# A change to a kernel

A Trainium2 kernel in raw Bass. Each change is traced through the code before it is run; then its result is given, and at the end why.

## The inputs

From the reference program:

~~~python
kernel_name = 'mk_gnn_resnorm_d4_gnn_r32_96f92c'
~~~

The reference program's inputs, by name, type and shape:

~~~text
x: float32 [50000, 128]
src: int32 [25000]
dst: int32 [25000]
edge_attr_128: float32 [25000, 128]
L0_gnn_W: float32 [128, 128]
L0_gnn_b: float32 [128]
L0_gnn_gamma: float32 [128]
L0_gnn_beta: float32 [128]
L1_gnn_weight: float32 [128, 128]
L1_gnn_bias: float32 [128]
L2_gnn_Wq: float32 [128, 128]
L2_gnn_bq: float32 [128]
L2_gnn_Wk: float32 [128, 128]
L2_gnn_bk: float32 [128]
L2_gnn_Wv: float32 [128, 128]
L2_gnn_bv: float32 [128]
L2_gnn_Wo: float32 [128, 128]
L2_gnn_bo: float32 [128]
L2_gnn_Wc: float32 [128, 8]
L2_gnn_bc: float32 [8]
L2_gnn_W1: float32 [128, 512]
L2_gnn_b1: float32 [512]
L2_gnn_W2: float32 [512, 128]
L2_gnn_b2: float32 [128]
L2_gnn_g1: float32 [128]
L2_gnn_be1: float32 [128]
L2_gnn_g2: float32 [128]
L2_gnn_be2: float32 [128]
L3_gnn_W: float32 [128, 128]
L3_gnn_b: float32 [128]
L3_gnn_alpha: float32 []
L3_gnn_gamma: float32 [128]
L3_gnn_beta: float32 [128]
~~~

## The kernel

This version passes the check below. Parts that the changes do not touch are left out, as marked.

~~~python
from contextlib import ExitStack
import concourse.bass as bass
from concourse import mybir
F32 = mybir.dt.float32
BF16 = mybir.dt.bfloat16
FP16 = mybir.dt.float16
I32 = mybir.dt.int32
ALU = mybir.AluOpType
ACT = mybir.ActivationFunctionType
AX = mybir.AxisListType
P = 128
D = 128
N = 50000
E = 25000
NH = 8
HD = D // NH
T = 200
EP = T * P
SC = 4
RE = P - 2
ET = T * RE
TB = 100
GT = 4
EG = T // GT
NJ = 8
NG = N // (P * NJ)
TAILP = (N - NG * P * NJ) // NJ
NCOL = (NG + 1) * NJ
# ... lines 29 to 32 left out
def after(n, k=1):
    return n * k + k
class Ctx:
    def __init__(self, nc, stack):
        self.nc, self.stack = nc, stack
        self.sems = []
        self.dram = {}
    def sb(self, stack, name, shape, dt=F32):
        return stack.enter_context(self.nc.sbuf_tensor(name, shape, dt))
    def ps(self, stack, name, shape, dt=F32):
        return stack.enter_context(self.nc.psum_tensor(name, shape, dt))
    def sem(self, stack, name):
        return stack.enter_context(self.nc.semaphore(name))
def clear_semaphores(nc, sems):
    with nc.Block() as block:
        @block.gpsimd
        def _(pool):
            for s in sems:
                pool.sem_clear(s)
def ids_phase(k):
    nc = k.nc
    with ExitStack() as st:
        rows = k.sb(st, "ids_rows_i", [TB, 2, 2, P], I32)
        rows_f = k.sb(st, "ids_rows_f", [TB, 2, 2, P])
        low = k.sb(st, "ids_low_i", [TB, 2, 2, P], I32)
        low_f = k.sb(st, "ids_low_f", [TB, 2, 2, P])
# ... lines 59 to 65 left out
        turned = k.sem(st, "ids_turned")
        stored = k.sem(st, "ids_stored")
        with nc.Block() as block:
            @block.sync
            def _(sp):
                sp.wait_ge(padded, 1)
                full = (E // P - TB)
                for a, ids in enumerate((k.src, k.dst)):
                    sp.dma_start(rows[:, a, 0, :], ids[0:TB * P].rearrange("(r e) -> r e", e=P)).then_inc(loaded, 16)
                    sp.dma_start(rows[0:full, a, 1, :],
                                 ids[TB * P:(TB + full) * P].rearrange("(r e) -> r e", e=P)).then_inc(loaded, 16)
                    sp.dma_start(rows[full:full + 1, a, 1, 0:E - (TB + full) * P],
                                 ids[(TB + full) * P:E].rearrange("(r e) -> r e", r=1)).then_inc(loaded, 16)
# ... lines 79 to 87 stand in the diff
                nc.vector.memset(rows[:, :, :, :], PAD_ID).then_inc(padded, 1)
                dve.wait_ge(loaded, 96)
                nc.vector.tensor_copy(rows_f[:, :, :, :], rows[:, :, :, :]).then_inc(step, 1)
                nc.vector.tensor_scalar(low[:, :, :, :], rows[:, :, :, :], 3, 127, ALU.arith_shift_right,
                                        ALU.bitwise_and).then_inc(step, 1)
                dve.wait_ge(step, 2)
                nc.vector.tensor_copy(low_f[:, :, :, :], low[:, :, :, :]).then_inc(step, 1)
                dve.wait_ge(turned, 1)
                nc.vector.tensor_copy(k.id_col[:, 0, :, :], pt[:, :, 0, 0:T]).then_inc(step, 1)
                nc.vector.tensor_copy(cols_i[:, :, :], pt[:, :, 0, 0:T]).then_inc(step, 1)
                nc.vector.tensor_copy(k.low_col[:, :, :], pt[:, :, 1, 0:T]).then_inc(step, 1)
# ... lines 99 to 108 left out
            def _(pe):
                pe.wait_ge(step, 3)
                for a in range(2):
                    for b in range(2):
                        nc.tensor.transpose(pt[:, a, 0, b * TB:(b + 1) * TB], rows_f[:, a, b, :], k.ident[0:TB, 0:TB])
                        last = nc.tensor.transpose(pt[:, a, 1, b * TB:(b + 1) * TB], low_f[:, a, b, :],
                                                   k.ident[0:TB, 0:TB])
                last.then_inc(turned, 1)
        k.done = [padded, loaded, step, turned, stored]
        clear_semaphores(nc, k.done)
def constants_phase(k):
    nc = k.nc
    with ExitStack() as st:
# ... lines 122 to 126 left out
        with nc.Block() as block:
            @block.gpsimd
            def _(pool):
                nc.gpsimd.iota(it[:, :], pattern=[[1, P]], base=0, channel_multiplier=0).then_inc(made, 1)
                nc.gpsimd.iota(ih[:, :], pattern=[[1, NCOL]], base=0, channel_multiplier=0).then_inc(made, 1)
                nc.gpsimd.iota(ip[:, :], pattern=[[0, 1]], base=0, channel_multiplier=1).then_inc(made, 1)
            @block.vector
            def _(dve):
                nc.vector.memset(k.ones[:, :], 1.0).then_inc(step, 1)
                nc.vector.memset(k.ones_bias[:, :], 1.0)
                nc.vector.memset(k.zeros[:, :], 0.0).then_inc(step, 1)
                nc.vector.memset(k.eps[:, :], EPS).then_inc(step, 1)
                dve.wait_ge(made, 3)
                nc.vector.tensor_copy(k.iota_row16[:, :], it[:, :])
                nc.vector.tensor_copy(k.iota_high16[:, :], ih[:, :])
                nc.vector.tensor_copy(k.iota_row[:, :], it[:, :]).then_inc(step, 1)
                nc.vector.tensor_copy(k.iota_high[:, :], ih[:, :]).then_inc(step, 1)
                nc.vector.tensor_copy(k.iota_part[:, :], ip[:, :]).then_inc(step, 1)
# ... lines 145 to 150 stand in the diff
                                        ALU.is_lt).then_inc(step, 1)
                nc.vector.tensor_scalar(k.last_part[:, :], k.iota_part[:, :], float(P - 1), None,
# ... lines 153 to 159 stand in the diff
        hot_high = k.sb(st, "cnt_hot_high", [P, 2, 2, NCOL], FP16)
        scan = k.sb(st, "cnt_scan", [P, NCOL])
        count = k.sb(st, "cnt_count", [P, NCOL])
        root = k.sb(st, "cnt_root", [P, NCOL])
        one_col = k.sb(st, "cnt_one", [P, NCOL])
        table = [k.ps(st, f"cnt_table{a}", [P, 512]) for a in range(2)]
        base = k.ps(st, "cnt_base", [P, 512])
        hot = k.sem(st, "cnt_hot")
        used = k.sem(st, "cnt_used")
# ... lines 169 to 174 stand in the diff
            def _(sp):
                for table, rows in fills:
                    with sp.Fori(0, NG) as n:
# ... lines 178 to 183 stand in the diff
                    for u in range(2):
                        n = i * 2 + u
                        dve.wait_ge(used, after(n))
                        for a in range(2):
                            nc.vector.tensor_scalar(hot_low[:, u, a, :], k.iota_row16[:, :],
                                                    k.low_col[:, a, bass.ds(n, 1)], None, ALU.is_equal)
                            nc.vector.tensor_scalar(hot_high[:, u, a, :], k.iota_high16[:, :],
                                                    k.high_col[:, a, bass.ds(n, 1)], None,
                                                    ALU.is_equal).then_inc(hot, 1)
                nc.vector.memset(one_col[:, :], 1.0).then_inc(step, 1)
                dve.wait_ge(used, T + 2)
                nc.vector.tensor_copy(count[:, :], table[0][:, 0:NCOL]).then_inc(step, 1)
                nc.vector.tensor_scalar(k.degree[:, :], table[1][:, 0:NCOL], 1.0, None, ALU.add).then_inc(step, 1)
# ... lines 197 to 209 left out
            def _(act):
                act.wait_ge(step, 3)
                nc.scalar.activation(root[:, :], k.degree[:, :], ACT.Sqrt).then_inc(rooted, 1)
            @block.tensor
            def _(pe):
                for a in range(2):
                    nc.tensor.matmul(table[a][:, 0:NCOL], k.zeros[:, 0:P], k.zeros[:, 0:NCOL], start=True, stop=False,
                                     skip_group_check=True)
                pe.sem_inc(used, 2)
                with pe.Fori(0, T // 2) as i:
                    for u in range(2):
                        n = i * 2 + u
                        pe.wait_ge(hot, after(n, 2))
                        for a in range(2):
                            mm = nc.tensor.matmul(table[a][:, 0:NCOL], hot_low[:, u, a, :], hot_high[:, u, a, :],
                                                  start=False, stop=False, skip_group_check=True)
                        mm.then_inc(used, 1)
                pe.wait_ge(step, 4)
                nc.tensor.matmul(base[:, 0:1], k.before[:, :], scan[:, NCOL - 1:NCOL], start=True,
                                 stop=True).then_inc(based, 1)
        clear_semaphores(nc, [hot, used, step, based, rooted, filled])
# ... lines 231 to 287 stand in the diff
                nc.vector.memset(load4[:, :, 3], 0)
                nc.vector.tensor_copy(load4[:, :, 2], eid[:, :])
# ... lines 290 to 384 stand in the diff
    with ExitStack() as st:
        row4 = k.sb(st, tag + "_row4", [TB, 2, P, 4], I32)
        row3 = k.sb(st, tag + "_row3", [TB, 2, 3, P])
# ... lines 388 to 390 left out
        same = k.sb(st, tag + "_same", [P, T])
        pt = k.ps(st, tag + "_pt", [P, 4, 512])
        s = {x: k.sem(st, f"{tag}_{x}") for x in ("loaded", "stored", "step", "turned", "shifted")}
        with nc.Block() as block:
# ... lines 395 to 440 left out
            def _(pe):
                if sorted_:
                    pe.wait_ge(s["step"], 4)
                    for c in range(3):
                        for b in range(2):
                            last = nc.tensor.transpose(pt[:, c, b * TB:(b + 1) * TB], row3[:, b, c, :],
# ... lines 447 to 449 left out
                    pe.sem_inc(s["turned"], 1)
                pe.wait_ge(s["shifted"], 16)
                for b in range(2):
                    last = nc.tensor.transpose(pt[:, 3, b * TB:(b + 1) * TB], nxt[:, b, :], k.ident[0:TB, 0:TB])
                last.then_inc(s["turned"], 1)
        clear_semaphores(nc, list(s.values()))
SS = 3
def segment_sum_phase(k, order, table, width, index, dest, tag, weigh, project=None, bias=None,
                      beside=None):
    nc = k.nc
    with ExitStack() as st:
        rows = k.sb(st, tag + "_rows", [P, SS, GT, width])
        row_b = k.sb(st, tag + "_row_b", [P, 2, GT, P])
        same = k.sb(st, tag + "_same", [P, 2, GT, P])
        cross = k.sb(st, tag + "_cross", [P, 2, GT, P])
        vals = k.sb(st, tag + "_vals", [P, 2, GT, D]) if weigh else None
        sums = k.sb(st, tag + "_sums", [P, SS, GT, D])
        acc = [k.ps(st, f"{tag}_acc{j}", [P, 512]) for j in range(GT)]
# ... lines 468 to 478 left out
        in0, out0 = list(k.gather_base), list(k.scatter_base)
# ... lines 480 to 482 left out
        sems = list(s.values())
        def landed(g):
            return in0[g % SS] + (g // SS + 1) * 16 * GT
        def stored(g):
            return out0[g % SS] + (g // SS + 1) * 16 * GT
# ... lines 488 to 598 left out
                def turn(g):
                    pe.wait_ge(s["copied"], (g + 1) * GT)
                    if g >= 2:
                        pe.wait_ge(s["turned_copied"], g - 1)
                    for j in range(GT):
                        mm = nc.tensor.transpose(pt[g % 2][:, j, :], sums[:, g % SS, j, :], k.ident[:, :])
                    mm.then_inc(s["turned"], 1)
# ... lines 606 to 624 left out
    def __init__(self, id_row, id_col, prev_col, last_idx, payload=None, eid=None):
        self.id_row, self.id_col, self.prev_col, self.last_idx = id_row, id_col, prev_col, last_idx
# ... lines 627 to 629 left out
        self.eng, self.sem, self.steps = eng, sem, steps
# ... lines 631 to 656 left out
def node_rows(table, n, p, width=D):
# ... lines 658 to 662 left out
    def __init__(self, k, st, tag, weight, bias=None, cols=NJ, out=None, spare=None):
# ... lines 664 to 668 left out
        self.turned = k.sem(st, tag + "_turned")
        self.copied = k.sem(st, tag + "_copied")
        self.made = k.sem(st, tag + "_made")
        self.free = k.sem(st, tag + "_free")
        self.sems = [self.turned, self.copied, self.made, self.free]
    def turn(self, pe, n, p, rows):
        pe.wait_ge(self.copied, n + 1)
        for j in range(self.cols):
            mm = self.k.nc.tensor.transpose(self.turned_ps[j // 4][:, j % 4, 0:p], rows[0:p, j, :],
                                            self.k.ident[0:p, 0:p])
        mm.then_inc(self.turned, 1)
# ... lines 680 to 699 left out
    def __init__(self, k, st, tag, cols=NJ, eps=EPS, factor=1.0, slots=2):
        self.k, self.cols, self.eps, self.factor = k, cols, eps, factor
        self.stats = k.sb(st, tag + "_stats", [P, slots, cols, 6])
        self.mean, self.gap, self.var, self.root, self.scale, self.shift = (
            k.sb(st, f"{tag}_{x}", [P, slots, cols]) for x in ("mean", "gap", "var", "root", "scale", "shift"))
# ... lines 705 to 711 left out
        self.sems = [self.seen, self.rooted, self.scaled, self.shifted, self.steps, self.set]
# ... lines 713 to 759 left out
        self.agg = k.sb(st, tag + "_agg", [P, 2, NJ, D])
# ... lines 761 to 767 left out
        self.sems = self.ready + [self.free, self.scaled, self.owned, self.made, self.used]
# ... lines 769 to 800 left out
        acc = k.ps(st, "mom_acc", [P, 512])
# ... lines 802 to 809 left out
            def _(sp):
                sp.dma_start(w[:, :], k.a["L0_gnn_W"]).then_inc(s["wloaded"], 16)
                sp.dma_start(gb[:, 0, :], k.a["L0_gnn_gamma"].partition_broadcast(P)).then_inc(s["wloaded"], 16)
                sp.dma_start(gb[:, 1, :], k.a["L0_gnn_beta"].partition_broadcast(P)).then_inc(s["wloaded"], 16)
                staggered(sp, (lambda *g: prop.load(sp, *g), 0))
            @block.gpsimd
            def _(pool):
                staggered(pool, (lambda *g: prop.scale(pool, *g), 0))
# ... lines 818 to 850 left out
            def _(act):
                act.wait_ge(s["pstep"], 4)
                nc.scalar.activation(work[:, 0, :], vb[:, 0:D], ACT.Sqrt, bias=k.eps[:, 0:1]).then_inc(s["astep"], 1)
# ... lines 854 to 859 left out
                def add(n, i, u, p):
                    pe.wait_ge(prop.made, n + 1)
                    for j in range(NJ):
                        mm = nc.tensor.matmul(acc[:, 0:D + 1], prop.y[0:p, u, j, 0:D], prop.y[0:p, u, j, :],
                                              start=False, stop=False, skip_group_check=True)
                    mm.then_inc(prop.used, 1)
                staggered(pe, (add, 0))
                pe.wait_ge(prop.used, NG + 3)
                pe.sem_inc(s["summed"], 1)
# ... lines 869 to 885 left out
            def _(sp):
                for dst, src in names:
                    sp.dma_start(dst, src).then_inc(got, 16)
                sp.wait_ge(got, 16 * len(names))
        clear_semaphores(nc, [got])
def split_biases(k, st, tag, biases, parts=None):
# ... lines 892 to 894 left out
    parts = parts or [k.sb(st, f"{tag}_parts{m}", [P, 4, w], BF16) for m, w in enumerate(widths)]
# ... lines 896 to 957 left out
            def _(pool):
                staggered(pool, (lambda *g: prop.scale(pool, *g), 0))
# ... lines 960 to 1043 left out
        self.id_col = k.sb(st, "w_id", [P, T])
        self.own, self.far, self.last = (k.sb(st, "w_" + x, [P, T], I32) for x in ("own", "far", "last"))
# ... lines 1046 to 1059 left out
        order = k.sb(st, "wo_order", [TB, 2, 2, T])
# ... lines 1061 to 1066 left out
            def _(sp):
                for rows, first in ((row4, 0), (next4, 1)):
                    sp.dma_start(rows[:, :, :, :], k.sorted4[first:first + ET, :]
                                 .rearrange("(b r e) c -> r b e c", b=2, e=RE)).then_inc(s["loaded"], 16)
# ... lines 1071 to 1086 left out
                v.tensor_copy(row3[:, :, 2, 0:RE], next4[:, :, :, 0]).then_inc(s["rows"], 1)
# ... lines 1088 to 1139 left out
RT = 2 * GT
RU = T // RT
RF = 3
def pipeline(units, *stages):
    for m in range(units + max(lag for _, lag in stages)):
        for stage, lag in stages:
            if 0 <= m - lag < units:
                stage(m - lag)
# ... lines 1148 to 1150 left out
        def sb(name, shape, dt=F32):
            return k.sb(st, "ro_" + name, shape, dt)
# ... lines 1153 to 1163 left out
        acc = [k.ps(st, f"ro_acc{u}", [P, RT, D]) for u in range(2)]
# ... lines 1165 to 1173 left out
        sems = list(s.values())
        in0, out0 = list(k.gather_base), list(k.scatter_base)
# ... lines 1176 to 1181 left out
        own, sent = y, far
# ... lines 1183 to 1371 left out
                def send(n):
                    g, u, w = (steps - 1) * RU + n, n % RF, n % 2
                    dve.wait_ge(s["inverse"], g + 1)
                    if n >= RF:
                        dve.wait_ge(s[f"put{u}"], out0[u] + n // RF * 16 * RT)
                    v.tensor_tensor(by_head(sent[real, u, :, :]), by_head(y[real, w, :, :]),
                                    per_head(inv[real, w, :], RE), ALU.mult).then_inc(s["sent"], 1)
# ... lines 1379 to 1429 left out
                def weigh(step):
                    def stage(n):
                        g, w = (step - 1) * RU + n, n % 2
                        act.wait_ge(s["scored"], g + 1)
                        act.wait_ge(s["valued"], RU + g - 1)
                        nc.scalar.activation(weight[real, w, :], score[real, w, :], ACT.Exp).then_inc(s["weighed"], 1)
                    return stage
# ... lines 1437 to 1487 left out
CE = CT * P
Q = NH * CH
# ... lines 1490 to 1502 left out
        ps = k.ps(st, "aw_ps", [P, 512])
# ... lines 1504 to 1524 left out
            def _(pe):
                nc.tensor.matmul(ps[0:3, 0:3 * D], be1[:, :], w[:, :, :].rearrange("p i d -> p (i d)"), start=True,
                                 stop=True).then_inc(s["made"], 1)
# ... lines 1528 to 1534 left out
        rows = k.sb(st, "sc_rows", [P, SC, C, 2 * D])
# ... lines 1536 to 1606 left out
                def add(g, i, u, p):
                    q = g % SC
                    dve.wait_ge(k.gathered[q], in0[q] + (g // SC + 1) * 32 * GT)
                    nc.vector.tensor_tensor(xin[:, u, :, :], rows[:, q, :, 0:D], rows[:, q, :, D:2 * D],
                                            ALU.add).then_inc(s["added"], 1)
                    dve.wait_ge(s["added"], g + 1)
                    norm.statistics(dve, g, u, P, xin[:, u, :, :])
# ... lines 1614 to 1636 left out
                def values(g, i, u, p):
                    act.wait_ge(s["made"], g + 2)
                    act.wait_ge(s["scored"], g + 1)
                    nc.scalar.activation(query[:, :, :], out_ps[0][:, :, :], ACT.Copy).then_inc(s["query"], 1)
                    act.wait_ge(s[f"value_put{u}"], i * 16 + 16)
                    nc.scalar.activation(value[:, u, :, :], out_ps[2][:, :, :], ACT.Copy).then_inc(s["value"], 1)
                act.sem_inc(s["copied"], 1)
# ... lines 1644 to 1682 left out
        def sb(name, shape, dt=F32):
            return k.sb(st, "sm_" + name, shape, dt)
        packed = sb("packed", [P, CT, Q])
        ids = sb("ids", [Q, CE + 2])
# ... lines 1687 to 1693 left out
        row = sb("row", [1, 6, Q])
# ... lines 1695 to 1731 left out
                    v.tensor_copy(score[:, kt * P:(kt + 1) * P], t_ps[0:Q, kt % 4, :]).then_inc(s["copied"], 1)
# ... lines 1733 to 1810 left out
            def _(act):
                act.wait_ge(s["step"], softmax_phase.shifted)
                nc.scalar.activation(p[:, :], score[:, :], ACT.Exp).then_inc(s["exp"], 1)
# ... lines 1814 to 1840 left out
        def sb(name, shape):
            return k.sb(st, "si_" + name, shape)
# ... lines 1843 to 1849 left out
        self.sems = list(self.s.values()) + self.norm.sems
# ... lines 1851 to 1855 left out
        s, sp, u = self.s, self.k.nc.sync, n % 2
# ... lines 1857 to 1863 left out
        s, sp, u = self.s, self.k.nc.sync, n % 2
# ... lines 1865 to 1915 left out
TL = 3
# ... lines 1917 to 1921 left out
        def sb(name, shape):
            return k.sb(st, "tf_" + name, shape)
# ... lines 1924 to 1926 left out
        x2, msum, rest = (sb(x, [P, TL, NJ, D]) for x in ("x2", "msum", "rest"))
# ... lines 1928 to 2071 left out
        clear_semaphores(nc, [x for norm in norms for x in norm.sems] + list(s.values()))
def mean_layer_phase(k, out):
    nc = k.nc
    a = k.a
    with ExitStack() as st:
        def sb(name, shape):
            return k.sb(st, "ml_" + name, shape)
# ... lines 2079 to 2082 left out
        x3, agg, y, z, shifted, scaled, total, res = (sb(x, [P, 2, NJ, D]) for x in
                                               ("x3", "agg", "y", "z", "shifted", "scaled", "total", "res"))
# ... lines 2085 to 2108 left out
            def _(act):
                nc.scalar.activation(mix[:, 1:2], mix[:, 0:1], ACT.Exp, scale=-1.0).then_inc(s["w_exp"], 1)
            @block.tensor
            def _(pe):
                nc.tensor.transpose(w_ps[:, 0:D], w[:, :], k.ident[:, :]).then_inc(s["w_turned"], 1)
        conv = Linear(k, st, "ml_conv", w_t[:, :], split_biases(k, st, "ml_bias", [bias[:, :]])[0])
        with nc.Block() as block:
# ... lines 2116 to 2132 left out
                def add(n, i, u, p):
                    paced(pool, k, s[f"ready{u}"], i * 32 + 32)
                    nc.gpsimd.tensor_tensor(agg[0:p, u, :, :], agg[0:p, u, :, :], x3[0:p, u, :, :],
                                            ALU.add).then_inc(s["summed"], 1)
# ... lines 2137 to 2149 left out
            def _(dve):
# ... lines 2151 to 2154 left out
                dve.sem_inc(s["added"], 2)
# ... lines 2156 to 2176 left out
                def last(n, i, u, p):
# ... lines 2178 to 2187 left out
            def _(act):
                act.sem_inc(conv.copied, 1)
                act.sem_inc(s["res_made"], 2)
                def finish(n, i, u, p):
                    act.wait_ge(s[f"stored{u}"], i * 16 + 16)
# ... lines 2193 to 2197 left out
            def _(pe):
                pe.sem_inc(conv.made, 1)
                def turn(n, i, u, p):
                    pe.wait_ge(s["y_made"], n + 1)
                    conv.turn(pe, n, p, y[:, u, :, :])
                staggered(pe, (turn, 0), (lambda n, i, u, p: conv.product(pe, n, p), 0))
        clear_semaphores(nc, [x for norm in norms for x in norm.sems] + conv.sems + list(s.values()))
ROUTING_STEPS = 4
def build(nc, a, out):
    k = Ctx(nc, None)
    k.a = a
# ... lines 2209 to 2220 stand in the diff
        k.layer1 = nc.dram_tensor("layer1", (N, 2 * D), F32, kind="Internal").ap()
        k.layer1_halves = k.layer1.rearrange("n (c d) -> (n c) d", c=2)
        k.masks = nc.dram_tensor("masks", (RU, P, RT * RE), F32, kind="Internal").ap()
        k.far = nc.dram_tensor("far", (RU, P, RT * D), F32, kind="Internal").ap()
        k.both = nc.dram_tensor("both", (RU, P, RT * D), F32, kind="Internal").ap()
        k.values = nc.dram_tensor("values", (EP, D + NH), F32, kind="Internal").ap()
        k.msum = nc.dram_tensor("msum", (N, D), F32, kind="Internal").ap()
        k.x3 = nc.dram_tensor("x3", (N, D), F32, kind="Internal").ap()
        k.x2 = nc.dram_tensor("x2", (N, D), F32, kind="Internal").ap()
        k.rest = nc.dram_tensor("rest", (N, D), F32, kind="Internal").ap()
# ... lines 2231 to 2237 left out
        k.zeros = k.sb(st, "zeros", [P, NJ * D])
        k.eps = k.sb(st, "eps", [P, 1])
        k.iota_row = k.sb(st, "iota_row", [P, P])
        k.iota_high = k.sb(st, "iota_high", [P, NCOL])
        k.iota_row16 = k.sb(st, "iota_row16", [P, P], FP16)
# ... lines 2243 to 2248 stand in the diff
        k.id_col = k.sb(st, "id_col", [P, 1, 2, T])
        k.node_idx = k.sb(st, "node_idx", [P, 2, T], I32)
        k.low_col = k.sb(st, "low_col", [P, 2, T])
        k.high_col = k.sb(st, "high_col", [P, 2, T])
        k.degree = k.sb(st, "degree", [P, NCOL])
        k.dinv = k.sb(st, "dinv", [P, NCOL])
        k.dinv2 = k.sb(st, "dinv2", [P, NCOL])
        k.start = k.sb(st, "start", [P, NCOL])
        k.dinv_src = k.sb(st, "dinv_src", [P, T])
        by_dst = Order(k.dst_row, k.id_col[:, 0, 1, :], k.sb(st, "d_prev", [P, T]), k.sb(st, "d_last", [P, T], I32))
        by_src = Order(k.sorted_row, k.sb(st, "s_id", [P, T]), k.sb(st, "s_prev", [P, T]),
                       k.sb(st, "s_last", [P, T], I32), k.sorted4, k.sb(st, "s_eid", [P, T], I32))
        constants_phase(k)
# ... lines 2262 to 2276 stand in the diff
            k.vals = k.sb(routing, "vals", [P, T, D])
            k.end_mask = k.sb(routing, "end_mask", [P, T, 2])
            k.handed = k.sb(routing, "handed", [TB, 2, 2, T])
# ... lines 2280 to 2315 left out
~~~

## The check

Each version is built for the chip and then run in the instruction-level simulator with its race detector on. The run must end, and the outputs must be finite and agree with the reference within bounds. A version can fail by a data race, a semaphore race, a deadlock, NaN or inf, wrong values, a read of memory that it has not written, or a refusal by the build. The simulator fills memory that was never written with NaN and refuses most reads of bytes that still belong to an earlier tile.

## Change 1, to the kernel above

~~~diff
--- before.py
+++ after.py
@@ -79,9 +79,8 @@
                 sp.wait_ge(step, 3)
                 for a, row in enumerate((k.src_row, k.dst_row)):
                     sp.dma_start(row[0:EP].rearrange("(b r e) -> r b e", b=2, e=P), rows_f[:, a]).then_inc(stored, 16)
-                sp.dma_start(k.low_row[0:EP].rearrange("(b r e) -> r b e", b=2, e=P), low_f[:, 0]).then_inc(stored, 16)
                 sp.dma_start(k.dst_row[EP:EP + 1].rearrange("(r e) -> r e", r=1), minus[:, :]).then_inc(stored, 16)
-                sp.wait_ge(stored, 64)
+                sp.wait_ge(stored, 48)
             @block.vector
             def _(dve):
                 nc.vector.memset(minus[:, :], -1.0)
@@ -145,6 +144,7 @@
                 dve.wait_ge(step, 6)
                 nc.vector.tensor_scalar(k.ident[:, :], k.iota_row[:, :], k.iota_part[:, 0:1], None,
                                         ALU.is_equal).then_inc(step, 1)
+                nc.vector.tensor_scalar(k.ident16[:, :], k.iota_row[:, :], k.iota_part[:, 0:1], None, ALU.is_equal)
                 nc.vector.tensor_scalar(k.before[:, :], k.iota_row[:, :], k.iota_part[:, 0:1], None,
                                         ALU.is_gt).then_inc(step, 1)
                 nc.vector.tensor_scalar(k.earlier[:, :], k.iota_row[:, :], k.iota_part[:, 0:1], None,
@@ -153,7 +153,8 @@
                                         ALU.is_equal).then_inc(step, 1)
                 dve.wait_ge(step, 10)
         clear_semaphores(nc, [made, step])
-def count_phase(k, fills):
+EARLY = 32
+def count_phase(k, fills, rows):
     nc = k.nc
     with ExitStack() as st:
         hot_low = k.sb(st, "cnt_hot_low", [P, 2, 2, P], FP16)
@@ -169,6 +170,9 @@
         step = k.sem(st, "cnt_step")
         based = k.sem(st, "cnt_based")
         filled = k.sem(st, "cnt_filled")
+        in0 = list(k.gather_base)
+        for u in range(SC):
+            k.gather_base[u] += EARLY // SC * 16 * GT
         rooted = k.sem(st, "cnt_rooted")
         with nc.Block() as block:
             @block.sync
@@ -178,6 +182,17 @@
                         sp.dma_start(node_rows(table, n, P), rows[:, :, :]).then_inc(filled, 16)
                     sp.dma_start(node_rows(table, NG, TAILP), rows[0:TAILP, :, :]).then_inc(filled, 16)
                 sp.wait_ge(filled, 16 * (NG + 1) * len(fills))
+            @block.gpsimd
+            def _(pool):
+                for g in range(EARLY + SC):
+                    if g >= SC:
+                        pool.wait_ge(k.gathered[g % SC], in0[g % SC] + g // SC * 16 * GT)
+                    if g < EARLY:
+                        for t in range(g * GT, (g + 1) * GT):
+                            nc.gpsimd.indirect_dma_start(
+                                out=rows[:, t, :], out_offset=None, in_=k.x,
+                                in_offset=bass.IndirectOffsetOnAxis(ap=k.node_idx[:, 0, t:t + 1], axis=0))\
+                                .then_inc(k.gathered[g % SC], 16)
             @block.vector
             def _(dve):
                 with dve.Fori(0, T // 2) as i:
@@ -231,57 +246,96 @@
 def paced(eng, k, sem, value):
     eng.wait_ge(sem, value)
     eng.sem_inc(k.paces, 1)
-def rank_phase(k):
+LS = 4
+US = 3
+def rank_and_sum_phase(k, order, rows):
     nc = k.nc
     with ExitStack() as st:
-        row_b = k.sb(st, "rank_row_b", [P, 2, 2, GT * P])
-        hot_low = k.sb(st, "rank_hot_low", [P, 2, P], FP16)
-        hot_high = k.sb(st, "rank_hot_high", [P, 2, NCOL], FP16)
+        src_b = k.sb(st, "rank_src_b", [P, 2, GT * P])
+        dst_b = k.sb(st, "rank_dst_b", [P, 2, GT, P])
+        hot_low = k.sb(st, "rank_hot_low", [P, 4, P], FP16)
+        hot_high = k.sb(st, "rank_hot_high", [P, 4, NCOL], FP16)
         low_hot = k.sb(st, "rank_low_hot", [P, 2, P])
-        twin = k.sb(st, "rank_twin", [P, 2, P])
+        twin = k.sb(st, "rank_twin", [P, 4, P])
         table_sb = k.sb(st, "rank_table_sb", [P, 2, NCOL])
         picked = k.sb(st, "rank_picked", [P, 2, 2, NCOL])
-        parts = k.sb(st, "rank_parts", [P, 2, 2])
-        ids_s = k.sb(st, "rank_ids_s", [P, 2 * GT])
-        dinv_s = k.sb(st, "rank_dinv_s", [P, 2 * GT])
+        parts = k.sb(st, "rank_parts", [P, 4, 2])
         eid = k.sb(st, "rank_eid", [P, T], I32)
         load4 = k.sb(st, "rank_payload", [P, T, 4], I32)
-        rank = k.sb(st, "rank_rank", [P, 2 * GT], I32)
-        load_s = k.sb(st, "rank_payload_slot", [P, 2 * GT, 4], I32)
+        rank = k.sb(st, "rank_rank", [P, T], I32)
+        same = k.sb(st, "rank_same", [P, 2, GT, P])
+        cross = k.sb(st, "rank_cross", [P, 2, GT, P])
+        sums = k.sb(st, "rank_sums", [P, US, GT, D])
         table = k.ps(st, "rank_table", [P, 512])
         look = [k.ps(st, f"rank_look{b}", [P, 2, 512]) for b in range(2)]
-        names = ["numbered", "filled", "row_ready0", "row_ready1", "row_free", "hot", "marked", "copied", "added",
-                 "looked", "look_free", "ids", "twins", "picks", "ranked", "slot_free0", "slot_free1"]
+        turned = k.ps(st, "rank_turned", [P, 4, P])
+        acc = [k.ps(st, f"rank_acc{b}", [P, 512]) for b in range(2)]
+        names = ["numbered", "filled", "src_ready0", "src_ready1", "dst_ready0", "dst_ready1", "low_made", "high_made",
+                 "twinned", "turned", "low_copied", "table_copied", "added", "looked", "rank_picked", "dinv_picked",
+                 "ranked", "weighed", "masked", "summed", "copied"]
         s = {x: k.sem(st, "rank_" + x) for x in names}
-        out0 = list(k.scatter_base)
-        for u in range(2):
-            k.scatter_base[u] += (EG // 2) * 16 * GT
-        sems = list(s.values())
-        s.update(sent0=k.scattered[0], sent1=k.scattered[1])
+        in0, out0 = list(k.gather_base), list(k.scatter_base)
+        for g in range(EARLY, EG):
+            k.gather_base[g % SC] += 16 * GT
+        for g in range(EG):
+            k.scatter_base[g % US] += 16 * GT
+            k.scatter_base[RF + g % 2] += 16 * GT
+        def landed(g):
+            return in0[g % SC] + (g - EARLY) // SC * 16 * GT + 16 * GT
+        def stored(g):
+            return out0[g % US] + g // US * 16 * GT + 16 * GT
+        def sent(g):
+            return out0[RF + g % 2] + g // 2 * 16 * GT + 16 * GT
         with nc.Block() as block:
             @block.sync
             def _(sp):
-                with sp.Fori(0, EG // 2) as i:
-                    for u in range(2):
-                        g = i * 2 + u
-                        sp.wait_ge(s["row_free"], after(g))
-                        for a, row in enumerate((k.low_row, k.src_row)):
-                            sp.dma_start(row_b[:, u, a, :],
-                                         row[bass.ds(g * (GT * P), GT * P)].partition_broadcast(P))\
-                              .then_inc(s[f"row_ready{u}"], 16)
+                def load_src(g):
+                    if g >= 2:
+                        sp.wait_ge(s["twinned"], (g - 1) * GT)
+                    sp.dma_start(src_b[:, g % 2, :], k.src_row[g * (GT * P):(g + 1) * (GT * P)].partition_broadcast(P))\
+                      .then_inc(s[f"src_ready{g % 2}"], 16)
+                def load_dst(g):
+                    if g >= 2:
+                        sp.wait_ge(s["masked"], g - 1)
+                    sp.dma_start(dst_b[:, g % 2, :, :].rearrange("p t e -> p (t e)"),
+                                 order.id_row[g * (GT * P):(g + 1) * (GT * P)].partition_broadcast(P))\
+                      .then_inc(s[f"dst_ready{g % 2}"], 16)
+                pipeline(EG, (load_src, 0), (load_dst, 0))
             @block.gpsimd
             def _(pool):
                 nc.gpsimd.iota(eid[:, :], pattern=[[P, T]], base=0, channel_multiplier=1).then_inc(s["numbered"], 1)
-                with pool.Fori(0, EG // 2) as i:
-                    for u in range(2):
-                        paced(pool, k, s["ranked"], after(i * 2 + u, GT) + 2)
-                        for j in range(GT):
-                            q = u * GT + j
-                            nc.gpsimd.indirect_dma_start(
-                                out=k.sorted4[:, :], out_offset=bass.IndirectOffsetOnAxis(ap=rank[:, q:q + 1], axis=0),
-                                in_=load_s[:, q, :], in_offset=None).then_inc(s[f"sent{u}"], 16)
-                        pool.wait_ge(s[f"sent{u}"], i * (16 * GT) + (out0[u] + 16 * GT))
-                        pool.sem_inc(s[f"slot_free{u}"], 1)
+                def gather(g):
+                    if g >= EARLY + SC:
+                        pool.wait_ge(k.gathered[g % SC], landed(g - SC))
+                    for t in range(g * GT, (g + 1) * GT):
+                        nc.gpsimd.indirect_dma_start(
+                            out=rows[:, t, :], out_offset=None, in_=k.x,
+                            in_offset=bass.IndirectOffsetOnAxis(ap=k.node_idx[:, 0, t:t + 1], axis=0))\
+                            .then_inc(k.gathered[g % SC], 16)
+                def send(g):
+                    pool.wait_ge(s["ranked"], (g + 1) * GT)
+                    if g >= 2:
+                        pool.wait_ge(k.scattered[RF + g % 2], sent(g - 2))
+                    for t in range(g * GT, (g + 1) * GT):
+                        nc.gpsimd.indirect_dma_start(
+                            out=k.sorted4[:, :], out_offset=bass.IndirectOffsetOnAxis(ap=rank[:, t:t + 1], axis=0),
+                            in_=load4[:, t, :], in_offset=None).then_inc(k.scattered[RF + g % 2], 16)
+                def scatter(g):
+                    pool.wait_ge(s["copied"], (g + 1) * GT)
+                    for j in range(GT):
+                        t = g * GT + j
+                        nc.gpsimd.indirect_dma_start(
+                            out=k.agg, out_offset=bass.IndirectOffsetOnAxis(ap=order.last_idx[:, t:t + 1], axis=0),
+                            in_=sums[:, g % US, j, :], in_offset=None, bounds_check=N - 1, oob_is_err=False)\
+                            .then_inc(k.scattered[g % US], 16)
+                def late_gather(m):
+                    if m % 2 == 0 and EARLY + m // 2 < EG:
+                        gather(EARLY + m // 2)
+                pipeline(EG, (late_gather, 0), (scatter, 1), (send, 0))
+                for g in range(EG - US, EG):
+                    pool.wait_ge(k.scattered[g % US], stored(g))
+                for g in range(EG - 2, EG):
+                    pool.wait_ge(k.scattered[RF + g % 2], sent(g))
             @block.vector
             def _(dve):
                 dve.wait_ge(s["numbered"], 1)
@@ -290,95 +344,118 @@
                 for a in range(2):
                     nc.vector.tensor_copy(load4[:, :, a], k.id_col[:, 0, a, :]).then_inc(s["filled"], 1)
                 dve.wait_ge(s["filled"], 2)
-                dve.sem_inc(s["row_free"], 2)
-                dve.sem_inc(s["look_free"], 2)
-                dve.sem_inc(s["ranked"], 2)
-                def one_hots(i, u, j):
-                    n = i * (2 * GT) + u * GT + j
-                    b = j % 2
-                    dve.wait_ge(s["added"], n + 1)
-                    dve.wait_ge(s["look_free"], n + 1)
-                    nc.vector.tensor_scalar(hot_low[:, b, :], k.iota_row16[:, :], k.low_col[:, 0, bass.ds(n, 1)],
-                                            None, ALU.is_equal)
-                    nc.vector.tensor_scalar(hot_high[:, b, :], k.iota_high16[:, :], k.high_col[:, 0, bass.ds(n, 1)],
-                                            None, ALU.is_equal).then_inc(s["hot"], 1)
+                def hots(n):
+                    b = n % 4
+                    if n >= 4:
+                        dve.wait_ge(s["added"], n - 2)
+                        dve.wait_ge(s["dinv_picked"], n - 3)
+                    nc.vector.tensor_scalar(hot_low[:, b, :], k.iota_row16[:, :], k.low_col[:, 0, n:n + 1], None,
+                                            ALU.is_equal).then_inc(s["low_made"], 1)
+                    nc.vector.tensor_scalar(hot_high[:, b, :], k.iota_high16[:, :], k.high_col[:, 0, n:n + 1], None,
+                                            ALU.is_equal).then_inc(s["high_made"], 1)
+                def twins(n):
+                    u, j = n // GT % 2, n % GT
                     if j == 0:
-                        dve.wait_ge(s[f"row_ready{u}"], i * 32 + 32)
-                        nc.vector.tensor_copy(ids_s[:, u * GT:(u + 1) * GT],
-                                              k.id_col[:, 0, 0, bass.ds(n, GT)]).then_inc(s["ids"], 1)
-                        dve.wait_ge(s["ids"], i * 2 + u + 1)
+                        dve.wait_ge(s[f"src_ready{u}"], n // (2 * GT) * 16 + 16)
+                    nc.vector.scalar_tensor_tensor(twin[:, n % 4, :], src_b[:, u, j * P:(j + 1) * P], k.id_col[:, 0, 0, n:n + 1],
+                                                   k.earlier[:, :], ALU.is_equal, ALU.mult,
+                                                   accum_out=parts[:, n % 4, 0:1]).then_inc(s["twinned"], 1)
+                def ranks(n):
+                    dve.wait_ge(s["twinned"], n + 1)
+                    dve.wait_ge(s["rank_picked"], n + 1)
+                    nc.vector.tensor_tensor(rank[:, n:n + 1], parts[:, n % 4, 0:1], parts[:, n % 4, 1:2],
+                                            ALU.add).then_inc(s["ranked"], 1)
+                def picks(n):
+                    b = n % 2
                     dve.wait_ge(s["looked"], n + 1)
-                    nc.vector.tensor_scalar(low_hot[:, b, :], row_b[:, u, 0, j * P:(j + 1) * P],
-                                            k.iota_part[:, 0:1], None, ALU.is_equal).then_inc(s["marked"], 1)
-                    dve.wait_ge(s["ranked"], n + 1)
-                    nc.vector.scalar_tensor_tensor(
-                        twin[:, b, :], row_b[:, u, 1, j * P:(j + 1) * P], ids_s[:, u * GT + j:u * GT + j + 1],
-                        k.earlier[:, :], ALU.is_equal, ALU.mult,
-                        accum_out=parts[:, b, 0:1]).then_inc(s["twins"], 1)
-                    if j == GT - 1:
-                        dve.wait_ge(s["twins"], n + 1)
-                        dve.sem_inc(s["row_free"], 1)
-                def read_back(i, u, j):
-                    n = i * (2 * GT) + u * GT + j
-                    b = j % 2
-                    q = u * GT + j
-                    dve.wait_ge(s["looked"], n + 3)
-                    nc.vector.tensor_tensor_reduce(picked[:, b, 0, :], look[b][:, 0, 0:NCOL], hot_high[:, b, :], 1.0, 0.0,
-                                                   ALU.mult, ALU.add, parts[:, b, 1:2]).then_inc(s["picks"], 1)
-                    nc.vector.tensor_tensor_reduce(picked[:, b, 1, :], look[b][:, 1, 0:NCOL], hot_high[:, b, :], 1.0, 0.0,
-                                                   ALU.mult, ALU.add, dinv_s[:, q:q + 1])\
-                        .then_inc(s["look_free"], 1)
-                    if j == 0:
-                        dve.wait_ge(s[f"slot_free{u}"], i + 1)
-                    dve.wait_ge(s["picks"], n + 1)
-                    dve.wait_ge(s["twins"], n + 1)
-                    if j == GT - 1:
-                        dve.wait_ge(s["look_free"], n + 3)
-                        nc.vector.tensor_copy(k.dinv_src[:, bass.ds(n - (GT - 1), GT)],
-                                              dinv_s[:, u * GT:(u + 1) * GT])
-                    nc.vector.tensor_copy(load_s[:, q, :], load4[:, bass.ds(n, 1), :])
-                    nc.vector.tensor_tensor(rank[:, q:q + 1], parts[:, b, 0:1], parts[:, b, 1:2],
-                                            ALU.add).then_inc(s["ranked"], 1)
-                dve.sem_inc(s["slot_free0"], 1)
-                dve.sem_inc(s["slot_free1"], 1)
-                def tiles(i, last):
-                    for q in range(2 * GT):
-                        if q < 2 * GT - 1:
-                            one_hots(i, (q + 1) // GT, (q + 1) % GT)
-                        elif not last:
-                            one_hots(i + 1, 0, 0)
-                        read_back(i, q // GT, q % GT)
-                one_hots(0, 0, 0)
-                with dve.Fori(0, EG // 2 - 1) as i:
-                    tiles(i, False)
-                tiles(EG // 2 - 1, True)
+                    dve.wait_ge(s["high_made"], n + 1)
+                    nc.vector.tensor_tensor_reduce(picked[:, b, 0, :], look[b][:, 0, 0:NCOL], hot_high[:, n % 4, :], 1.0, 0.0,
+                                                   ALU.mult, ALU.add, parts[:, n % 4, 1:2])\
+                        .then_inc(s["rank_picked"], 1)
+                    nc.vector.tensor_tensor_reduce(picked[:, b, 1, :], look[b][:, 1, 0:NCOL], hot_high[:, n % 4, :], 1.0, 0.0,
+                                                   ALU.mult, ALU.add, k.dinv_src[:, n:n + 1])\
+                        .then_inc(s["dinv_picked"], 1)
+                def masks(n):
+                    if n % GT:
+                        return
+                    g, u = n // GT, n // GT % 2
+                    if g >= 2:
+                        dve.wait_ge(s["summed"], (g - 1) * GT)
+                    dve.wait_ge(s[f"dst_ready{u}"], g // 2 * 16 + 16)
+                    own, prev = (c[:, g * GT:g * GT + GT].unsqueeze(2).broadcast_to([P, GT, P])
+                                 for c in (order.id_col, order.prev_col))
+                    nc.vector.tensor_tensor(same[:, u, :, :], dst_b[:, u, :, :], own, ALU.is_equal)
+                    nc.vector.tensor_tensor(cross[:, u, :, :], dst_b[:, u, :, :], prev,
+                                            ALU.is_equal).then_inc(s["masked"], 1)
+                pipeline(T, (hots, 0), (twins, 0), (ranks, 2), (picks, 1), (masks, 2))
             @block.scalar
             def _(act):
-                with act.Fori(0, T // 2) as i:
-                    for b in range(2):
-                        n = i * 2 + b
-                        act.wait_ge(s["added"], n + 2)
-                        nc.scalar.activation(table_sb[:, b, :], table[:, 0:NCOL], ACT.Copy).then_inc(s["copied"], 1)
+                def copy_table(n):
+                    act.wait_ge(s["added"], n + 1)
+                    if n >= 2:
+                        act.wait_ge(s["looked"], n - 1)
+                    nc.scalar.activation(table_sb[:, n % 2, :], table[:, 0:NCOL], ACT.Copy)\
+                        .then_inc(s["table_copied"], 1)
+                def copy_low(n):
+                    act.wait_ge(s["turned"], n + 1)
+                    if n >= 2:
+                        act.wait_ge(s["looked"], n - 1)
+                    nc.scalar.activation(low_hot[:, n % 2, :], turned[:, n % 4, :], ACT.Copy)\
+                        .then_inc(s["low_copied"], 1)
+                def copy_sums(n):
+                    g = n // GT
+                    if g >= US:
+                        act.wait_ge(k.scattered[g % US], stored(g - US))
+                    act.wait_ge(s["summed"], n + 1)
+                    nc.scalar.activation(sums[:, g % US, n % GT, :], acc[n % 2][:, 0:D], ACT.Copy)\
+                        .then_inc(s["copied"], 1)
+                def weigh(n):
+                    g = n // GT
+                    if g >= EARLY:
+                        act.wait_ge(k.gathered[g % SC], landed(g))
+                    act.wait_ge(s["dinv_picked"], n + 1)
+                    nc.scalar.activation(rows[:, n, :], rows[:, n, :], ACT.Copy, scale=k.dinv_src[:, n:n + 1])\
+                        .then_inc(s["weighed"], 1)
+                pipeline(T, (copy_table, 0), (copy_low, 0), (copy_sums, LS), (weigh, LS - 1))
             @block.tensor
             def _(pe):
-                pe.sem_inc(s["looked"], 2)
-                pe.sem_inc(s["added"], 1)
                 nc.tensor.matmul(table[:, 0:NCOL], k.ident[:, :], k.start[:, :], start=True, stop=False,
                                  skip_group_check=True).then_inc(s["added"], 1)
-                with pe.Fori(0, T // 2) as i:
-                    for b in range(2):
-                        n = i * 2 + b
-                        pe.wait_ge(s["hot"], n + 1)
-                        pe.wait_ge(s["copied"], n + 1)
-                        pe.wait_ge(s["look_free"], n + 1)
-                        pe.wait_ge(s["marked"], n + 1)
-                        nc.tensor.matmul(table[:, 0:NCOL], hot_low[:, b, :], hot_high[:, b, :], start=False,
-                                         stop=False, skip_group_check=True).then_inc(s["added"], 1)
-                        nc.tensor.matmul(look[b][:, 0, 0:NCOL], low_hot[:, b, :], table_sb[:, b, :], start=True,
-                                         stop=True)
-                        nc.tensor.matmul(look[b][:, 1, 0:NCOL], low_hot[:, b, :], k.dinv[:, :], start=True,
-                                         stop=True).then_inc(s["looked"], 1)
-        clear_semaphores(nc, sems)
+                def turn(n):
+                    pe.wait_ge(s["low_made"], n + 1)
+                    if n >= 4:
+                        pe.wait_ge(s["low_copied"], n - 3)
+                    nc.tensor.matmul(turned[:, n % 4, :], hot_low[:, n % 4, :], k.ident16[:, :], start=True,
+                                     stop=True).then_inc(s["turned"], 1)
+                def add(n):
+                    pe.wait_ge(s["high_made"], n + 1)
+                    pe.wait_ge(s["table_copied"], n + 1)
+                    nc.tensor.matmul(table[:, 0:NCOL], hot_low[:, n % 4, :], hot_high[:, n % 4, :], start=False,
+                                     stop=False, skip_group_check=True).then_inc(s["added"], 1)
+                def look_up(n):
+                    b = n % 2
+                    pe.wait_ge(s["low_copied"], n + 1)
+                    if n >= 2:
+                        pe.wait_ge(s["dinv_picked"], n - 1)
+                    nc.tensor.matmul(look[b][:, 0, 0:NCOL], low_hot[:, b, :], table_sb[:, b, :], start=True, stop=True)
+                    nc.tensor.matmul(look[b][:, 1, 0:NCOL], low_hot[:, b, :], k.dinv[:, :], start=True,
+                                     stop=True).then_inc(s["looked"], 1)
+                def sum_up(n):
+                    g, j = n // GT, n % GT
+                    pe.wait_ge(s["weighed"], n + 1)
+                    if j == 0:
+                        pe.wait_ge(s["masked"], g + 1)
+                    if n >= 2:
+                        pe.wait_ge(s["copied"], n - 1)
+                    mm = nc.tensor.matmul(acc[n % 2][:, 0:D], same[:, g % 2, j, :], rows[:, n, :], start=True,
+                                          stop=n == 0)
+                    if n:
+                        before = sums[:, g % US, j - 1, :] if j else sums[:, (g - 1) % US, GT - 1, :]
+                        pe.wait_ge(s["copied"], n)
+                        mm = nc.tensor.matmul(acc[n % 2][:, 0:D], cross[:, g % 2, j, :], before, start=False, stop=True)
+                    mm.then_inc(s["summed"], 1)
+                pipeline(T, (turn, 0), (add, 0), (look_up, 0), (sum_up, LS))
+        clear_semaphores(nc, list(s.values()))
 def order_phase(k, order, tag):
     nc = k.nc
     sorted_ = order.payload is not None
@@ -2209,12 +2286,11 @@
     k.x, k.src, k.dst = a["x"], a["src"], a["dst"]
     with ExitStack() as st:
         k.paces = k.sem(st, "paces")
-        k.gather_base, k.scatter_base = [0] * SC, [0] * RF
+        k.gather_base, k.scatter_base = [0] * SC, [0] * (RF + 2)
         k.gathered = [k.sem(st, f"gathered{u}") for u in range(SC)]
-        k.scattered = [k.sem(st, f"scattered{u}") for u in range(RF)]
+        k.scattered = [k.sem(st, f"scattered{u}") for u in range(RF + 2)]
         k.src_row = nc.dram_tensor("src_row", (EP + 1,), F32, kind="Internal").ap()
         k.dst_row = nc.dram_tensor("dst_row", (EP + 1,), F32, kind="Internal").ap()
-        k.low_row = nc.dram_tensor("low_row", (EP,), F32, kind="Internal").ap()
         k.sorted4 = nc.dram_tensor("sorted4", (EP, 4), I32, kind="Internal").ap()
         k.sorted_row = nc.dram_tensor("sorted_row", (EP + 1,), F32, kind="Internal").ap()
         k.agg = nc.dram_tensor("agg", (N, D), F32, kind="Internal").ap()
@@ -2243,6 +2319,7 @@
         k.iota_high16 = k.sb(st, "iota_high16", [P, NCOL], FP16)
         k.iota_part = k.sb(st, "iota_part", [P, 1])
         k.ident = k.sb(st, "ident", [P, P])
+        k.ident16 = k.sb(st, "ident16", [P, P], FP16)
         k.before = k.sb(st, "before", [P, P])
         k.earlier = k.sb(st, "earlier", [P, P])
         k.last_part = k.sb(st, "last_part", [P, 1])
@@ -2262,15 +2339,12 @@
         ids_phase(k)
         with ExitStack() as filling:
             bo_rows = k.sb(filling, "bo_rows", [P, NJ, D])
+            x_src = k.sb(filling, "x_src", [P, T, D])
             load_constants(k, [(bo_rows[:, j, :], a["L2_gnn_bo"].partition_broadcast(P)) for j in range(NJ)])
-            count_phase(k, [(k.agg, k.zeros[:, :].rearrange("p (j d) -> p j d", j=NJ)), (k.msum, bo_rows)])
-        rank_phase(k)
-        order_phase(k, by_dst, "ord_d")
+            order_phase(k, by_dst, "ord_d")
+            count_phase(k, [(k.agg, k.zeros[:, :].rearrange("p (j d) -> p j d", j=NJ)), (k.msum, bo_rows)], x_src)
+            rank_and_sum_phase(k, by_dst, x_src)
         order_phase(k, by_src, "ord_s")
-        def by_degree(dve, out, rows, g):
-            w = k.dinv_src[:, g * GT:(g + 1) * GT].unsqueeze(2).broadcast_to([P, GT, D])
-            return nc.vector.tensor_tensor(out, rows, w, ALU.mult)
-        segment_sum_phase(k, by_dst, k.x, D, k.node_idx[:, 0, :], k.agg, "gcn", by_degree)
         moments_phase(k)
         capsules_phase(k)
         with ExitStack() as routing:
~~~

### Trace

1. The hunks in order.
- `ids_phase`: the `k.low_row` store goes, and the `stored` wait drops from 64 to 48.
- `constants_phase`: adds an FP16 `k.ident16`.
- `count_phase`: takes `rows`, raises `gather_base`, and gains a Pool stream of 32 gather groups on `k.gathered`.
- `rank_phase` becomes `rank_and_sum_phase`: new slots in SBUF, PSUM `turned` and `acc`, 21 semaphores, `scattered[3]` and `[4]`.
- `build`: `RF + 2` scatter semaphores, `ident16`, `x_src`, `order_phase` for dst moved forward, the "gcn" segment sum removed.

2. Does 48 match the stores? Two row stores plus the `dst_row` tail store make three DMAs, or 48. The only printed reader of `low_row` was the removed loop. Agrees.

3. `ident16` has no increment of its own. The next instruction, which writes `k.before`, increments `step`. DVE is in-order and the phase ends with `dve.wait_ge(step, 10)`, whose count is unchanged. Its inputs follow `dve.wait_ge(step, 6)`. It is written before `turn` reads it.

4. Early gathers. At g=4 Pool waits `in0 + 64`, the four DMAs of g=0. At g=20 it waits 320, five groups on that semaphore. At g=32..35 it waits 512, the last groups. Only one group per semaphore is in flight, so no later increment can fill an earlier count. `gather_base` rises 8*64=512, matching. The inner `rows` of the sync function is local to that function, so the Pool closure sees `x_src`.

5. Late gathers: `landed(32)` = 512+0+64 = 576. `gather(36)` waits `landed(32)`; `gather(49)`, issued at m=34, waits `landed(45)`. ACT's `weigh` waits `landed(g)` for each g≥32, so every gather is met before the phase ends. Are pad indices inside `k.x`? No `bounds_check` is given; `node_idx` is written on left-out lines, and the old phase received the same index array for `k.x`, but its call is hidden too. This remains unseen.

6. PSUM space: `table` 1, `look` 2×2, `turned` [P,4,128] fp32 = 2 KiB, so 1, `acc` 2: exactly 8 banks. No printed PSUM tensor outlives its phase. In SBUF `x_src` is 100 KiB, `bo_rows` 4, the rank tiles about 43; the printed persistent tiles are a few tens of KiB. That is well below the roughly 208 KiB usable.

7. Bank collision on `turned`: PE writes slot n%4 while ACT may read another slot of the same bank. The Trainium skill, page "PSUM — Partial Sum Buffer", makes any two engines on one bank and quadrant an error even at different addresses. The printed wait, `low_copied >= n-3`, would not suffice alone. But PE runs `turn(n)`, `add(n)`, `look_up(n)`, and `look_up(n)` waits `low_copied >= n+1`. So `turn(1)` issues only after `copy_low(0)` finished; at n=100 likewise. The bank is never shared in time.

8. `table`: the opening matmul makes `added` 1. `copy_table(0)` waits 1; `add(0)` waits `table_copied` 1 and makes 2; `copy_table(1)` waits 2. Strict alternation, and copy n holds tiles before n, which is what rank needs. `look[b]`: `look_up(n)` waits `dinv_picked >= n-1`, hence `picks(n-2)` is done. `acc[n%2]`: `sum_up(n)` waits `copied >= n-1`, hence `copy_sums(n-2)`. The cross matmul follows with `start=False` in the same bank, with no other clear there in between. Tile 0 is start and stop in one.

9. `hots(n)` reuses slot n%4: `added >= n-2` means the opener and adds 0..n-4. `turn(n-4)` precedes `add(n-4)` on PE, whose matmuls complete in program order. `picks(n-4)` is covered by `dinv_picked >= n-3`.

10. `parts`, on DVE itself: `twins(n)` overwrites slot n-4, read by `ranks(n-4)`, and does not wait on `ranked`. Is that read finished? At trip n-1, `ranks(n-3)` waited `rank_picked >= n-2`, the increment of `picks(n-3)`, issued after `ranks(n-4)` at trip n-2. In a strict FIFO engine that read is over. The read-after-write hazard, which the skill's VectorE page warns of, is closed by `twinned >= n+1` and `rank_picked >= n+1` in `ranks(n)`. `picked` slot n%2 is covered by `ranks(n-1)` waiting `rank_picked >= n`.

11. Loads. `load_src(2)` waits `twinned >= 4`, group 0. `twins(8)` waits `src_ready0 >= 32`, the second load. `load_dst(2)` waits `masked >= 1`; `masks` group 2 waits `dst_ready0 >= 32`. At g=49: `twinned >= 192` and `dst_ready1` 400, its 25th load. `same`/`cross` slot g%2 waits `summed >= (g-1)*4`, all of group g-2.

12. `sums`: `copy_sums(12)` waits `stored(0)` before slot 0 is rewritten. PE's carried read of slot 0, j=3 is `sum_up(4)`, long before `summed >= 13`. Carry: `sum_up(n)` waits `copied >= n`. Pool `scatter(g)` waits all four copies, and scatter g+3 is behind ACT's wait on `stored(g)`, so a count is never filled early. The end waits `stored(47..49)` and `sent(48)`, `sent(49)`.

13. Deadlock. ACT trip m: `copy_low(m)` needs PE `turn(m)`; `look_up(m)` needs that copy; PE's `sum_up(m-4)` needs `weigh(m-4)` from ACT trip m-1 and `copy_sums(m-5)`, also trip m-1. DVE `picks(m-1)` needs `look_up(m-1)`, which needs `picks(m-3)`. `masks(4g)` at DVE trip 4g+2 needs `summed` through tile 4g-5, PE trip 4g-1. Pool `scatter(g-3)` needs `send(g-3)` first, ranked up to 4g-8, reached before ACT trip 4g+4. `gather(49)` at Pool trip 34 is ahead of ACT's need at trip 199. No cycle.

14. Operands. `turn` multiplies FP16 by FP16 into fp32 PSUM and gives low-by-edge, the old `low_hot` layout. `picks` reads one PSUM input. `weigh` scales by a [P,1] pointer after `dinv_picked >= n+1`. Pool touches no PSUM.

15. Moved order: `agg` is filled under `sp.wait_ge(filled, ...)`, 49*2*16, before the rank block scatters into it. `order_phase` for dst takes `dst_row` and `id_col`, both from `ids_phase`; its vector lines are left out. It completes before `prev_col` and `last_idx` are read.

16. Weighing: no fault found in the printed lines. The riskiest new access is the PE write into the shared `turned` bank, closed by `pe.wait_ge(s["low_copied"], n + 1)` in the preceding `look_up`. The residual risk is the hidden pad clamp and the hidden order lines. A pass is forecast.

Verdict before the run: it passes the check (chance of passing: 82 in 100).

### Result

The version passed the check. It also gave the right result on a Trainium2 chip.

## Why change 1 passed

A near version failed with a data race:

~~~text
RaceCondition: Single-core race (core 0)
WRITE(rank_twin) without proper synchronization with prior op WRITE(rank_twin) which is DVE instruction #848, but this WRITE is only synchronized with DVE instructions through #845.
[cut]
~~~

From that version to this one (the hunks that bear on the fault; 3 others are left out):

~~~diff
--- before.py
+++ after.py
@@ -254,10 +254,10 @@
         src_b = k.sb(st, "rank_src_b", [P, 2, GT * P])
         dst_b = k.sb(st, "rank_dst_b", [P, 2, GT, P])
-        hot_low = k.sb(st, "rank_hot_low", [P, 2, P], FP16)
-        hot_high = k.sb(st, "rank_hot_high", [P, 2, NCOL], FP16)
+        hot_low = k.sb(st, "rank_hot_low", [P, 4, P], FP16)
+        hot_high = k.sb(st, "rank_hot_high", [P, 4, NCOL], FP16)
         low_hot = k.sb(st, "rank_low_hot", [P, 2, P])
-        twin = k.sb(st, "rank_twin", [P, P])
+        twin = k.sb(st, "rank_twin", [P, 4, P])
         table_sb = k.sb(st, "rank_table_sb", [P, 2, NCOL])
-        picked = k.sb(st, "rank_picked", [P, NCOL])
+        picked = k.sb(st, "rank_picked", [P, 2, 2, NCOL])
         parts = k.sb(st, "rank_parts", [P, 4, 2])
         eid = k.sb(st, "rank_eid", [P, T], I32)
@@ -357,5 +358,5 @@
                     if j == 0:
                         dve.wait_ge(s[f"src_ready{u}"], n // (2 * GT) * 16 + 16)
-                    nc.vector.scalar_tensor_tensor(twin[:, :], src_b[:, u, j * P:(j + 1) * P], k.id_col[:, 0, 0, n:n + 1],
+                    nc.vector.scalar_tensor_tensor(twin[:, n % 4, :], src_b[:, u, j * P:(j + 1) * P], k.id_col[:, 0, 0, n:n + 1],
                                                    k.earlier[:, :], ALU.is_equal, ALU.mult,
                                                    accum_out=parts[:, n % 4, 0:1]).then_inc(s["twinned"], 1)
~~~

The likeliest break was DVE overwriting its own scratch. `twins(n)` writes `twin[:, n % 4, :]`, last written by `twins(n-4)`. At trip n-1, `ranks(n-3)` runs `dve.wait_ge(s["twinned"], n + 1)` with its own n, so it waits for `twinned` n-2, which covers writes 0 to n-3. The old write to that slot is therefore confirmed before it is overwritten.

The near version had one buffer, `twin[:, :]`. The same wait reaches only `twins(n-3)`. The `rank_picked` wait beside it reaches `picks(n-3)`, issued after `twins(n-2)`. No printed wait ahead of `twins(n)` reaches `twins(n-1)`, which writes the same bytes. The message names this: WRITE(rank_twin) against a prior WRITE(rank_twin), #848, with synchronization only through #845. Likely #848 is `twins(0)`, behind two `hots(0)` instructions that follow the `load4` copies confirmed by `dve.wait_ge(s["filled"], 2)`; the later write is then `twins(1)`.

The deciding rule comes from the message: on DVE, a second write to the same bytes needs a wait or an explicit drain covering the first. The Trainium skill's VectorE page states a same-engine hazard for read after write, not for write after write, and no chip run of the near version is shown. The `hot_low`, `hot_high` and `picked` slots changed too; the message does not name them.

The trace in hindsight. Step 10 came nearest: its waits for `parts`, written by the same instruction as `twin`, also order the `twin` slots, but `twin` itself, the buffer the near version raced on, is never named. The final step picks the `turned` bank as the riskiest access; its closure by `low_copied` holds, but no shown run goes without it. Step 5 (pad indices) and step 15 (order lines) rested on left-out lines; the pass and the correct chip result settle both for this test's inputs. Recounted and found right: 48, 576, 400, eight PSUM banks, about 43 KiB of rank tiles.

To carry over. When unrolled VectorE work writes a discarded full-size output beside an accumulator, check that output's slot count against the newest own-engine write that an earlier wait confirms: here waits that never reach n-1 suit four slots and not one.
